# A change to a kernel

A Trainium2 kernel in raw Bass. Each change is traced through the code before it is run; then its result is given, and at the end why.

## The inputs

From the reference program:

~~~python
kernel_name = 'mk_sandwich_d2_jaxref_r8_1597f1'
~~~

The reference program's inputs, by name, type and shape:

~~~text
L0_attn_hidden_states: float32 [1, 2048, 256]
L0_attn_w_qa: float32 [192, 256]
L0_attn_q_a_ln_w: float32 [192]
L0_attn_w_qb: float32 [3072, 192]
L0_attn_w_kva: float32 [128, 256]
L0_attn_kv_a_ln_w: float32 [64]
L0_attn_w_kvb: float32 [4096, 64]
L0_attn_w_o: float32 [256, 2048]
L0_ffn_gate_weight: float32 [8, 256]
L0_ffn_gate_w: float32 [8, 176, 256]
L0_ffn_up_w: float32 [8, 176, 256]
L0_ffn_down_w: float32 [8, 256, 176]
L0_ffn_sh_gate_w: float32 [352, 256]
L0_ffn_sh_up_w: float32 [352, 256]
L0_ffn_sh_down_w: float32 [256, 352]
L1_attn_W_in: float32 [256, 256]
L1_attn_b_in: float32 [256]
L1_attn_W_gate: float32 [256, 256]
L1_attn_b_gate: float32 [256]
L1_attn_forget_lambda: float32 [256]
L1_ffn_wq_gate: int32 [704, 256]
L1_ffn_s_gate: float32 [704]
L1_ffn_wq_up: int32 [704, 256]
L1_ffn_s_up: float32 [704]
L1_ffn_wq_down: int32 [256, 704]
L1_ffn_s_down: float32 [256]
~~~

## The kernel

This version passes the check below. Parts that the changes do not touch are left out, as marked.

~~~python
from contextlib import ExitStack
import numpy as np
import concourse.bass as bass
from concourse import mybir
F32 = mybir.dt.float32
F32R = mybir.dt.float32r
BF16 = mybir.dt.bfloat16
F16 = mybir.dt.float16
I32 = mybir.dt.int32
ALU = mybir.AluOpType
ACT = mybir.ActivationFunctionType
AX = mybir.AxisListType
P = 128
T = 2048
D = 256
KD = D // P
NT = T // P
BT = 512
NB = T // BT
TPB = BT // P
H, QL, KVL, DN, DR, DV = 16, 192, 64, 128, 64, 128
DQ = KVL + DR
LAT = QL + KVL + DR
SCALE = float(DN + DR) ** -0.5
# ... lines 25 to 35 left out
class Chain:
    def __init__(self, eng, sem):
        self.eng, self.sem, self.n = eng, sem, 0
    def inc(self, ins):
        self.n += 1
        ins.then_inc(self.sem, 1)
    def wait(self):
        self.eng.wait_ge(self.sem, self.n)
def f(ap):
    return ap.bitcast(F32)
def build(nc, x, w_lat, w_qn, w_qpe, w_kn, w_v, w_o, q_ln, kv_ln, cos2, sin2, gw, wg, wu, wd, sel,
          l_in, l_gate, l_b, l_lam, qg, qu, qd, sg, su, sd, out):
    with ExitStack() as whole:
        sems = {}
        def sem(name):
            if name not in sems:
                sems[name] = whole.enter_context(nc.semaphore(name))
            return sems[name]
# ... lines 54 to 57 left out
        def sb(ctx, name, shape, dt=F32):
            return ctx.enter_context(nc.sbuf_tensor(own(name), shape, dt))
        def ps(ctx, name, shape, dt=F32):
            return ctx.enter_context(nc.psum_tensor(own(name), shape, dt))
        def phase_end():
            nums = sorted(s.num for s in sems.values())
# ... lines 64 to 68 left out
        X = sb(whole, "X", [P, NT, D])
        ident = sb(whole, "ident", [P, P])
# ... lines 71 to 77 left out
        def pool_rsqrt(pool, ch, dst, src, eps, scale=1.0):
# ... lines 79 to 81 left out
        def add_normed(dve, ch, t, y, tmp, varied="v2", read="v5"):
# ... lines 83 to 86 left out
            ch.inc(dve.scalar_tensor_tensor(out=nmr[:, t:t + 1], in0=mv[:, t, 0:1], scalar=-1.0, in1=rs[:, t:t + 1],
# ... lines 88 to 91 left out
            dve.tensor_tensor(X[:, t, :], X[:, t, :], tmp, ALU.add).then_inc(sem("v6"), 1)
        with ExitStack() as att:
            kT_hi = sb(att, "kT_hi", [P, T], F32R)
            kT_lo = sb(att, "kT_lo", [P, T], F32R)
            c_hi = sb(att, "c_hi", [P, NT, 66], F16)
            c_lo = sb(att, "c_lo", [P, NT, 66], F16)
            cqT0 = sb(att, "cqT0", [P, T])
            cqT1 = sb(att, "cqT1", [QL - P, T])
            Wq0 = sb(att, "Wq0", [P, (H + 1) * DQ])
            Wq1 = sb(att, "Wq1", [QL - P, (H + 1) * DQ])
# ... lines 102 to 105 left out
            with ExitStack() as pre:
# ... lines 107 to 110 left out
                wk = sb(pre, "wk", [P, H, KVL])
                wv = sb(pre, "wv", [P, H, KVL])
# ... lines 113 to 115 left out
                kln = sb(pre, "kln", [P, KVL])
# ... lines 117 to 128 left out
                with nc.Block() as block:
                    @block.sync
                    def _(sp):
                        for g in range(4):
                            sp.dma_start(X[:, 4 * g:4 * g + 4, :], x[:, 4 * g:4 * g + 4, :]).then_inc(sem("dma_x"), 16)
# ... lines 134 to 137 left out
                    def _(act):
# ... lines 139 to 148 left out
                        for t in range(NT):
# ... lines 150 to 153 left out
                            act.activation(xnT[:, b], pt[b][:, 0:D].rearrange("p (k n) -> p k n", k=KD), ACT.Copy).then_inc(sem("a1"), 1)
# ... lines 155 to 159 left out
                            act.activation(junk[:, 0:KVL], pl[b][:, QL:QL + KVL], ACT.Square,
                                           accum_out=ss[:, t, 1:2]).then_inc(sem("a2"), 1)
                        for j in range(H // 2):
                            act.wait_ge(sem("p5"), j + 1)
                            act.activation(Wvo_hi[0:64, j], pa[j % 2][0:64, 0:D], ACT.Copy).then_inc(sem("a3"), 1)
                            act.activation(Wvo_hi[64:128, j], pa[j % 2][64:128, D:2 * D], ACT.Copy).then_inc(sem("a3"), 1)
                    @block.gpsimd
                    def _(pool):
                        ch = Chain(pool, sem("gp"))
                        pool.memset(mhalf[:], -0.5)
                        pool.memset(ident[:], 0.0)
                        ch.inc(pool.memset(identb[:], 0.0))
                        ch.inc(pool.memset(maskb[:], 0.0))
                        pool.memset(Wq0[:, H * DQ:], 0.0)
                        pool.memset(Wq1[:, H * DQ:], 0.0)
                        pool.memset(c_hi[:, :, 64:65], 1.0)
                        pool.memset(c_hi[:, :, 65:66], 0.0)
                        ch.inc(pool.memset(c_lo[:, :, 64:66], 0.0))
                        ch.wait()
                        ch.inc(pool.affine_select(out=ident[:], in_=ident[:], compare_op=ALU.not_equal, fill=1.0, base=0,
                                                  pattern=[[-1, P]], channel_multiplier=1))
                        ch.inc(pool.affine_select(out=identb[:], in_=identb[:], compare_op=ALU.not_equal, fill=1.0, base=0,
                                                  pattern=[[-1, P]], channel_multiplier=1))
                        ch.inc(pool.affine_select(out=maskb[:], in_=maskb[:], compare_op=ALU.is_ge, fill=MASKED, base=0,
# ... lines 184 to 190 left out
                        for t in range(NT):
# ... lines 192 to 194 left out
                            ch.inc(pool.tensor_scalar(rr[:, t, 0:1], ss[:, t, 0:1], 1.0 / QL, RMS_EPS, ALU.mult, ALU.add))
                            ch.inc(pool.tensor_scalar(rr[:, t, 1:2], ss[:, t, 1:2], 1.0 / KVL, RMS_EPS, ALU.mult, ALU.add))
# ... lines 197 to 199 left out
                    def _(dve):
                        ch = Chain(dve, sem("dv"))
                        def normed(t):
                            dve.wait_ge(sem("dma_x"), 64)
                            ch.inc(dve.bn_stats(stats[:, t, :], X[:, t, :]))
# ... lines 205 to 209 left out
                            dve.tensor_scalar(xn[:, t % 2, :], X[:, t, :], mv[:, t, 0:1], rs[:, t:t + 1],
                                              ALU.subtract, ALU.mult).then_inc(sem("v2"), 1)
                        normed(0)
                        for t in range(NT):
# ... lines 214 to 223 left out
                            dve.tensor_scalar(N[:, QL:QL + KVL], L[:, QL:QL + KVL], rr[:, t, 1:2], None, ALU.mult)
                            ch.inc(dve.tensor_copy(lat[:, b, 0:DR], L[:, QL + KVL:LAT]))
# ... lines 226 to 230 left out
                            ch.inc(dve.tensor_tensor(r[:, 32:64], kp[:, 0:32], sn[:, t, 32:64], ALU.mult))
                            ch.inc(dve.tensor_tensor(lat[:, b, DR:2 * DR], kp, cs[:, t, :], ALU.mult))
                            dve.tensor_copy(c_hi[:, t, 0:KVL], N[:, QL:QL + KVL]).then_inc(sem("dv"), 1)
                            ch.n += 1
                            ch.wait()
                            dve.tensor_tensor(N[:, QL + KVL:LAT], lat[:, b, DR:2 * DR], r, ALU.add).then_inc(sem("v3"), 1)
                            ch.inc(dve.tensor_tensor(c_lo[:, t, 0:KVL], N[:, QL:QL + KVL], c_hi[:, t, 0:KVL], ALU.subtract))
                            dve.wait_ge(sem("p3"), t + 1)
                            sl = slice(t * P, (t + 1) * P)
                            dve.tensor_copy(cqT0[:, sl], pk[b][:, 0:P]).then_inc(sem("v4"), 1)
                            dve.tensor_copy(cqT1[:, sl], pk[b][0:64, P:2 * P]).then_inc(sem("v4"), 1)
                            ch.inc(dve.tensor_copy(kT_hi[:, sl], pk[b][:, 2 * P:3 * P]))
                            ch.wait()
                            dve.tensor_tensor(kT_lo[:, sl], pk[b][:, 2 * P:3 * P], f(kT_hi[:, sl]), ALU.subtract).then_inc(sem("v4"), 1)
                        dve.wait_ge(sem("dma_w3"), 16 * 9)
                        for w in (wk, wv):
                            dve.tensor_tensor(w[:], w[:], kln[:].unsqueeze(1).to_broadcast([P, H, KVL]), ALU.mult).then_inc(sem("v5"), 1)
                        q0 = Wq0[:, 0:H * DQ].rearrange("p (h d) -> p h d", h=H)
                        q1 = Wq1[:, 0:H * DQ].rearrange("p (h d) -> p h d", h=H)
                        dve.tensor_scalar(q0[:, :, KVL:DQ], wqp0[:], qln0[:], None, ALU.mult)
                        dve.tensor_scalar(q1[:, :, KVL:DQ], wqp1[:], qln1[:], None, ALU.mult)
                        for g in range(2):
                            dve.wait_ge(sem("p4"), g + 1)
                            h8 = slice(8 * g, 8 * g + 8)
                            dve.tensor_scalar(q0[:, h8, 0:KVL], pt[g][:].rearrange("p (h d) -> p h d", h=8), qln0[:], None, ALU.mult)
                            dve.tensor_scalar(q1[:, h8, 0:KVL], pl[g][0:64, :].rearrange("p (h d) -> p h d", h=8), qln1[:], None, ALU.mult)
                        for j in range(H // 2):
                            dve.wait_ge(sem("a3"), 2 * j + 2)
                            dve.tensor_tensor(Wvo_lo[0:64, j], pa[j % 2][0:64, 0:D], f(Wvo_hi[0:64, j]), ALU.subtract)
                            dve.tensor_tensor(Wvo_lo[64:128, j], pa[j % 2][64:128, D:2 * D], f(Wvo_hi[64:128, j]),
                                              ALU.subtract).then_inc(sem("v6"), 1)
                    @block.tensor
                    def _(pe):
                        def transposed(t):
# ... lines 265 to 269 left out
                            for k in range(KD):
                                m = pe.transpose(pt[t % 2][:, k * P:(k + 1) * P], xn[:, t % 2, k * P:(k + 1) * P], ident[:])
# ... lines 272 to 274 left out
                        for t in range(NT):
# ... lines 276 to 283 left out
                                m = pe.matmul(pl[b][:, 0:LAT], xnT[:, b, k, :], wl[:, k, :], start=(k == 0), stop=(k == KD - 1))
                            m.then_inc(sem("p2"), 1)
                            pe.wait_ge(sem("v3"), t + 1)
                            if t >= 2:
                                pe.wait_ge(sem("v4"), 3 * (t - 1))
                            N = latn[:, b]
                            pe.transpose(pk[b][:, 0:P], N[:, 0:P], ident[:])
                            pe.transpose(pk[b][0:64, P:2 * P], N[:, P:QL], ident[:])
                            pe.transpose(pk[b][:, 2 * P:3 * P], N[:, QL:LAT], ident[:]).then_inc(sem("p3"), 1)
                        pe.wait_ge(sem("v5"), 2)
                        pe.wait_ge(sem("v4"), 3 * NT)
                        for g in range(2):
                            for j in range(8):
                                h = 8 * g + j
                                pe.matmul(pt[g][:, j * 64:(j + 1) * 64], wqn[:, h, 0:P], wk[:, h, :], start=True, stop=True)
                                m = pe.matmul(pl[g][0:64, j * 64:(j + 1) * 64], wqn[:, h, P:QL], wk[:, h, :], start=True, stop=True)
                            m.then_inc(sem("p4"), 1)
                        for j in range(H // 2):
                            if j >= 2:
                                pe.wait_ge(sem("v6"), j - 1)
                            pair = wv[:, 2 * j:2 * j + 2, :]
                            pe.matmul(pa[j % 2][:, 0:D], pair, wo[:, 2 * j, :], start=True, stop=True)
                            pe.matmul(pa[j % 2][:, D:2 * D], pair, wo[:, 2 * j + 1, :], start=True, stop=True).then_inc(sem("p5"), 1)
# ... lines 307 to 388 stand in the diff
                            turn(0)
# ... lines 390 to 464 stand in the diff
                            ch.inc(pool.tensor_tensor(q, q, cs[:, t, :], ALU.mult))
                            ch.wait()
                            pool.tensor_tensor(q, q, r, ALU.add).then_inc(sem("roped"), 1)
# ... lines 468 to 519 stand in the diff
                with nc.Fori(0, H) as h:
                    with nc.Block() as block:
                        head(block, h, False)
                    phase_end()
            with ExitStack() as op:
                OT_hi = sb(op, "OT_hi", [P, 2, 8, P], F32R)
                OT_lo = sb(op, "OT_lo", [P, 2, 8, P], F32R)
                tmp = sb(op, "tmp", [P, 2, D])
                pt = [[ps(op, f"po{b}{k}", [P, 512]) for k in range(2)] for b in range(2)]
                py = [ps(op, f"py{b}", [P, 512]) for b in range(2)]
                with nc.Block() as block:
                    @block.tensor
                    def _(pe):
                        def turn(t):
                            for k in range(2):
                                if t >= 2:
                                    pe.wait_ge(sem("v1"), 2 * (t - 2) + k + 1)
                                for j in range(4):
                                    m = pe.transpose(pt[t % 2][k][:, j * P:(j + 1) * P], O[:, t, (4 * k + j) * P:(4 * k + j + 1) * P], ident[:])
                                m.then_inc(sem("p1"), 1)
                        turn(0)
                        for t in range(NT):
                            if t + 1 < NT:
                                turn(t + 1)
# ... lines 544 to 554 left out
                    def _(act):
                        for t in range(NT):
                            for k in range(2):
# ... lines 558 to 560 left out
                                act.activation(OT_hi[:, t % 2, 4 * k:4 * k + 4], pt[t % 2][k][:].rearrange("p (j n) -> p j n", j=4),
                                               ACT.Copy).then_inc(sem("a1"), 1)
                    @block.gpsimd
                    def _(pool):
# ... lines 565 to 569 left out
                    def _(dve):
                        ch = Chain(dve, sem("dv"))
                        def split(t):
                            for k in range(2):
                                dve.wait_ge(sem("a1"), 2 * t + k + 1)
                                dve.tensor_tensor(OT_lo[:, t % 2, 4 * k:4 * k + 4], pt[t % 2][k][:].rearrange("p (j n) -> p j n", j=4),
                                                  f(OT_hi[:, t % 2, 4 * k:4 * k + 4]), ALU.subtract).then_inc(sem("v1"), 1)
# ... lines 577 to 583 left out
        def turned_norm(xT_hi, xT_lo):
            with ExitStack() as c:
                xn = sb(c, "xn", [P, 4, D])
                pt = [ps(c, f"pt{b}", [P, 512]) for b in range(4)]
                with nc.Block() as block:
                    @block.vector
                    def _(dve):
                        ch = Chain(dve, sem("dv"))
                        def centred(t):
# ... lines 593 to 595 left out
                            dve.tensor_scalar(xn[:, t % 4, :], X[:, t, :], mv[:, t, 0:1], rs[:, t:t + 1],
                                              ALU.subtract, ALU.mult).then_inc(sem("v2"), 1)
                        def low(t):
                            dve.wait_ge(sem("a1"), t + 1)
                            sl = slice(t * P, (t + 1) * P)
                            dve.tensor_tensor(xT_lo[:, :, sl], pt[t % 4][:, 0:D].rearrange("p (k n) -> p k n", k=KD),
                                              f(xT_hi[:, :, sl]), ALU.subtract).then_inc(sem("v3"), 1)
                        for t in range(NT + 4):
                            if t < NT:
                                ch.inc(dve.bn_stats(stats[:, t, :], X[:, t, :]))
# ... lines 606 to 612 left out
                    def _(pool):
# ... lines 614 to 618 left out
                    def _(pe):
                        for t in range(NT):
# ... lines 621 to 623 left out
                            for k in range(KD):
                                m = pe.transpose(pt[t % 4][:, k * P:(k + 1) * P], xn[:, t % 4, k * P:(k + 1) * P], ident[:])
                            m.then_inc(sem("p1"), 1)
                    @block.scalar
                    def _(act):
                        for t in range(NT):
                            act.wait_ge(sem("p1"), t + 1)
                            act.activation(xT_hi[:, :, t * P:(t + 1) * P], pt[t % 4][:, 0:D].rearrange("p (k n) -> p k n", k=KD),
                                           ACT.Copy).then_inc(sem("a1"), 1)
                phase_end()
        def split_weights(parts):
            with ExitStack() as c:
                width = 1760
                raw = sb(c, "raw", [P, 2, width])
                with nc.Block() as block:
                    @block.sync
                    def _(sp):
                        for n, (src, hi, lo) in enumerate(parts):
                            if n >= 2:
                                sp.wait_ge(sem("v1"), n - 1)
                            rows, cols = hi.shape[0], hi.free_size()
# ... lines 645 to 649 left out
                    def _(act):
                        for n, (src, hi, lo) in enumerate(parts):
                            act.wait_ge(sem("dma_w" if n % 2 == 0 else "dma_w2"), 16 * (n // 2 + 1))
                            rows, cols = hi.shape[0], hi.free_size()
                            r = raw[0:rows, n % 2, 0:cols]
                            if len(hi.shape) == 3:
                                r = r.rearrange("p (a b) -> p a b", a=hi.shape[1])
                            act.activation(hi, r, ACT.Copy).then_inc(sem("a1"), 1)
                    @block.vector
                    def _(dve):
                        for n, (src, hi, lo) in enumerate(parts):
                            dve.wait_ge(sem("a1"), n + 1)
                            rows, cols = hi.shape[0], hi.free_size()
                            r = raw[0:rows, n % 2, 0:cols]
                            if len(hi.shape) == 3:
                                r = r.rearrange("p (a b) -> p a b", a=hi.shape[1])
                            dve.tensor_tensor(lo, r, f(hi), ALU.subtract).then_inc(sem("v1"), 1)
                phase_end()
        def gated_ffn(xT, wg_, wu_, wd_, n_m, rows, n_routed=0, selb=None, wT=None, g_scale=None, u_scale=None, store=False):
            with ExitStack() as c:
                sgb = sb(c, "sgb", [P, 2, BT])
                hb = sb(c, "hb", [P, 2, BT])
                h_hi = sb(c, "h_hi", [P, 3, BT], F32R)
                h_lo = sb(c, "h_lo", [P, 3, BT], F32R)
                y = sb(c, "y", [P, TPB, D])
                tmp = sb(c, "tmp", [P, 2, D])
                pG = [ps(c, f"pG{b}", [P, BT]) for b in range(2)]
                pU = [ps(c, f"pU{b}", [P, BT]) for b in range(2)]
                pW = [ps(c, f"pW{b}", [P, BT]) for b in range(2)]
# ... lines 679 to 684 left out
                with nc.Block() as block:
                    @block.tensor
                    def _(pe):
                        def up(n):
                            tb, m = divmod(n, n_m)
                            b, r, ts = n % 2, rows[m], slice(tb * BT, (tb + 1) * BT)
                            fs = slice(m * P, m * P + r)
# ... lines 692 to 705 left out
                        def down(n):
# ... lines 707 to 712 left out
                            for q in range(TPB):
                                qs_ = slice(q * P, (q + 1) * P)
                                for j, (a, w) in enumerate(((h_hi, wd_[0]), (h_hi, wd_[1]), (h_lo, wd_[0]))):
# ... lines 716 to 726 left out
                    def _(act):
                        def silu(n):
# ... lines 729 to 733 left out
                            kw = {"scale": g_scale[0:r, m:m + 1]} if g_scale is not None else {}
                            act.activation(sgb[0:r, b], pG[b][0:r, :], ACT.Silu, **kw).then_inc(sem("a1"), 1)
                        silu(0)
                        for n in range(N):
# ... lines 738 to 745 left out
                            act.activation(h_hi[0:r, n % 3], hb[0:r, b], ACT.Copy).then_inc(sem("a2"), 1)
                            if n + 1 < N:
                                silu(n + 1)
                            if m == n_m - 1:
# ... lines 750 to 752 left out
                                for k in range(2):
                                    act.activation(y[:, 2 * k:2 * k + 2, :], pY[k][:], ACT.Copy).then_inc(sem("a3"), 1)
                    @block.gpsimd
                    def _(pool):
# ... lines 757 to 761 left out
                    def _(dve):
# ... lines 763 to 783 left out
                        for n in range(N):
# ... lines 785 to 789 left out
                            dve.tensor_tensor(h_lo[0:r, n % 3], hb[0:r, b], f(h_hi[0:r, n % 3]), ALU.subtract).then_inc(sem("v3"), 1)
# ... lines 791 to 795 left out
                    if store:
                        @block.sync
                        def _(sp):
                            for tb in range(NB):
                                sp.wait_ge(sem("v6"), TPB * (tb + 1))
                                sp.dma_start(out[:, tb * TPB:(tb + 1) * TPB, :], X[:, tb * TPB:(tb + 1) * TPB, :]).then_inc(sem("dma_out"), 16)
# ... lines 802 to 804 left out
        with ExitStack() as moe:
# ... lines 806 to 819 left out
            with ExitStack() as c:
# ... lines 821 to 834 left out
                with nc.Block() as block:
                    @block.sync
                    def _(sp):
# ... lines 838 to 841 left out
                    def _(pool):
# ... lines 843 to 850 left out
                    def _(act):
                        act.wait_ge(sem("dma_w2"), 16)
                        act.activation(gw_[0][:], gwr[:], ACT.Copy).then_inc(sem("a1"), 1)
                        for tb in range(NB):
                            act.wait_ge(sem("p1"), tb + 1)
                            act.activation(lgT[:, tb * BT:(tb + 1) * BT], pg[tb % 2][0:NE, :], ACT.Copy).then_inc(sem("a2"), 1)
                        act.wait_ge(sem("v2"), 1)
                        act.activation(S[:], S[:], ACT.Exp).then_inc(sem("a3"), 1)
                        for b in range(2):
                            act.wait_ge(sem("p3"), b + 1)
                            act.activation(wT[:, b * 1024:(b + 1) * 1024], pw[b][0:3 * NE, :], ACT.Copy).then_inc(sem("a4"), 1)
                    @block.tensor
                    def _(pe):
# ... lines 864 to 883 left out
                    def _(dve):
                        ch = Chain(dve, sem("dv"))
                        def step(ins):
# ... lines 887 to 901 left out
                        dve.tensor_tensor(gw_[1][:], gwr[:], f(gw_[0][:]), ALU.subtract).then_inc(sem("v1"), 1)
# ... lines 903 to 905 left out
                        dve.tensor_tensor(S[:], L[:], over(small[:, 0, :]), ALU.subtract).then_inc(sem("v2"), 1)
# ... lines 907 to 926 left out
        with ExitStack() as lru:
# ... lines 928 to 932 left out
            with ExitStack() as c:
# ... lines 934 to 945 left out
                with nc.Block() as block:
                    @block.sync
                    def _(sp):
# ... lines 949 to 951 left out
                    def _(pe):
# ... lines 953 to 972 left out
                    def _(act):
                        act.wait_ge(sem("dma_w"), 32)
                        act.wait_ge(sem("v3"), 1)
                        act.activation(z[:, 0, :], z[:, 1, :], ACT.Exp, scale=-1.0).then_inc(sem("a2"), 1)
                        for n, (tb, e, w) in enumerate(gates):
                            act.wait_ge(sem("p1"), n + 1)
                            dst = (si, al)[w][:, e, tb * BT:(tb + 1) * BT]
                            act.activation(dst, pg[n % 4][:], ACT.Sigmoid, bias=lb[:, w, e:e + 1]).then_inc(sem("a1"), 1)
                        act.wait_ge(sem("v3"), 2)
                        act.wait_ge(sem("a1"), len(gates))
                        for e in range(KD):
                            act.activation(al[:, e, :], al[:, e, :], ACT.Exp, scale=z[:, 5, e:e + 1]).then_inc(sem("a3"), 1)
                        for e in range(KD):
                            act.wait_ge(sem("v1"), e + 1)
                            act.activation(be[:, e, :], be[:, e, :], ACT.Sqrt, bias=eps[:]).then_inc(sem("a4"), 1)
                    @block.gpsimd
                    def _(pool):
# ... lines 990 to 995 left out
                    def _(dve):
                        ch = Chain(dve, sem("dv"))
                        def step(ins):
# ... lines 999 to 1036 left out
        with ExitStack() as ffn:
# ... lines 1038 to 1043 left out
            with ExitStack() as c:
# ... lines 1045 to 1047 left out
                with nc.Block() as block:
                    @block.sync
                    def _(sp):
# ... lines 1051 to 1056 left out
                    def _(dve):
# ... lines 1058 to 1067 left out
                    def _(act):
                        for k, w in enumerate((qg_, qu_, qd_)):
                            act.wait_ge(sem("v1"), 4 if k == 2 else k + 1)
                            act.activation(w[0][:], w32[k][:], ACT.Copy).then_inc(sem("a1"), 1)
# ... lines 1072 to 1126 left out
~~~

## The check

Each version is built for the chip and then run in the instruction-level simulator with its race detector on. The run must end, and the outputs must be finite and agree with the reference within bounds. A version can fail by a data race, a semaphore race, a deadlock, NaN or inf, wrong values, a read of memory that it has not written, or a refusal by the build. The simulator fills memory that was never written with NaN and refuses most reads of bytes that still belong to an earlier tile.

## Change 1, to the kernel above

~~~diff
--- before.py
+++ after.py
@@ -307,82 +307,110 @@
                 phase_end()
             O = sb(att, "O", [P, NT, H * KVL])
             with ExitStack() as loop:
-                qs = sb(loop, "qs", [P, 2, DQ])
+                qs = sb(loop, "qs", [P, 4, DQ])
                 qt = sb(loop, "qt", [P, 2, DR])
                 qT_hi = sb(loop, "qT_hi", [P, 2, P], F32R)
                 qT_lo = sb(loop, "qT_lo", [P, 2, P], F32R)
-                pr = sb(loop, "pr", [P, 2, T])
-                pT_hi = sb(loop, "pT_hi", [P, 3, BT], F16)
-                pT_lo = sb(loop, "pT_lo", [P, 3, BT], F16)
+                pr = sb(loop, "pr", [P, 3, T])
+                pT_hi = sb(loop, "pT_hi", [P, 4, BT], F16)
+                pT_lo = sb(loop, "pT_lo", [P, 4, BT], F16)
                 cmx = sb(loop, "cmx", [P, 2, 4])
-                nmx = sb(loop, "nmx", [P, 2])
+                nmx = sb(loop, "nmx", [P, 4])
                 rl = sb(loop, "rl", [P, 2])
                 pS = [ps(loop, f"pS{b}", [P, BT]) for b in range(4)]
                 pT = [ps(loop, f"pT{b}", [P, BT]) for b in range(2)]
                 pO = ps(loop, "pO", [P, BT])
                 pQ = ps(loop, "pQ", [P, BT])
-                chunks = [[(c, min(4, i % NT + 1 - 4 * c)) for c in range(i % NT // 4 + 1)] for i in range(NT + 1)]
-                first = [sum(len(chunks[j]) for j in range(i)) for i in range(NT + 1)]
-                ahead = 3
+                order = [t for k in range(NT // 2) for t in (NT - 1 - k, k)]
+                tile_at = lambda p: order[p % NT]
+                chunk = [(p, c, min(4, tile_at(p) + 1 - 4 * c)) for p in range(NT + 1) for c in range(tile_at(p) // 4 + 1)]
+                first = [next(n for n, k in enumerate(chunk) if k[0] == p) for p in range(NT + 1)] + [len(chunk)]
+                n_chunks = first[NT]
+                LEAD = first[1]
+                LAG = 2
+                QLEAD = 3
+                plan = []
+                behind = 0
+                for p in range(1, NT + 1):
+                    n = first[p + 1] - first[p]
+                    for k in range(n):
+                        plan.append(("scores", first[p] + k))
+                        last = k == n - 1
+                        if last:
+                            plan.append(("turn", p + 1))
+                        for _ in range(min(n, 2) if last else int(k < n - 2)):
+                            plan.append(("probs", behind))
+                            if behind >= LAG:
+                                plan.append(("values", behind - LAG))
+                            behind += 1
+                    plan.append(("project", p + QLEAD))
+                assert behind == n_chunks
+                plan += [("values", n_chunks - LAG + k) for k in range(LAG)]
                 def head(block, h, lead):
-                    begun = {} if lead else {"projected": 3, "q_copied": 3, "roped": 3, "q_turned": 2, "q_hi": 2, "q_lo": 2,
-                                             "scored": 1, "maximum": 1, "exped": 1}
+                    begun = {} if lead else {"projected": 1 + QLEAD, "q_copied": 1 + QLEAD, "roped": 1 + QLEAD, "q_turned": 2,
+                                             "q_hi": 2, "q_lo": 2, "scored": LEAD, "maximum": 1}
                     def done(eng, name, item):
                         n = item + 1 - begun.get(name, 0)
                         if n > 0:
                             eng.wait_ge(sem(name), n)
                     @block.tensor
                     def _(pe):
-                        def project(i):
-                            if i >= 1:
-                                done(pe, "q_hi", i - 1)
-                                done(pe, "q_lo", i - 1)
-                            sl = slice(i % NT * P, (i % NT + 1) * P)
-                            ws = slice(0, DQ) if lead else bass.ds((h + i // NT) * DQ, DQ)
+                        def project(p):
+                            turned = p - QLEAD + 1 if p > QLEAD else p - 1
+                            if turned >= 0:
+                                done(pe, "q_hi", turned)
+                                done(pe, "q_lo", turned)
+                            if p >= 1:
+                                done(pe, "q_copied", p - 1)
+                            t = tile_at(p)
+                            sl = slice(t * P, (t + 1) * P)
+                            ws = slice(0, DQ) if lead else bass.ds((h + p // NT) * DQ, DQ)
                             pe.matmul(pQ[:, 0:DQ], cqT0[:, sl], Wq0[:, ws], start=True, stop=False)
                             pe.matmul(pQ[:, 0:DQ], cqT1[:, sl], Wq1[:, ws], start=False, stop=True).then_inc(sem("projected"), 1)
-                        def turn(i):
-                            done(pe, "roped", i)
-                            pe.transpose(pQ[:, P:2 * P], qs[:, i % 2, :], ident[:]).then_inc(sem("q_turned"), 1)
-                        def scores(i, c, n):
-                            at = first[i] + c
+                        def turn(p):
+                            done(pe, "roped", p)
+                            if p >= 1:
+                                done(pe, "q_copied", p + QLEAD - 1 if p > 1 else p)
+                            pe.transpose(pQ[:, P:2 * P], qs[:, p % 4, :], ident[:]).then_inc(sem("q_turned"), 1)
+                        def scores(at):
+                            p, c, n = chunk[at]
                             if c == 0:
-                                done(pe, "q_hi", i)
-                                done(pe, "q_lo", i)
+                                done(pe, "q_hi", p)
+                                done(pe, "q_lo", p)
                             if at >= 4:
                                 done(pe, "exped", at - 4)
                             w = max(256, n * P)
                             o, ks = pS[at % 4][:, 0:w], slice(c * BT, c * BT + w)
-                            pe.matmul(o, qT_hi[:, i % 2], kT_hi[:, ks], start=True, stop=False)
-                            pe.matmul(o, qT_hi[:, i % 2], kT_lo[:, ks], start=False, stop=False)
-                            if c == len(chunks[i]) - 1:
+                            pe.matmul(o, qT_hi[:, p % 2], kT_hi[:, ks], start=True, stop=False)
+                            pe.matmul(o, qT_hi[:, p % 2], kT_lo[:, ks], start=False, stop=False)
+                            if c == tile_at(p) // 4:
                                 pe.matmul(pS[at % 4][:, (n - 1) * P:n * P], identb[:], maskb[:], start=False, stop=False,
                                           skip_group_check=True)
-                            pe.matmul(o, qT_lo[:, i % 2], kT_hi[:, ks], start=False, stop=True).then_inc(sem("scored"), 1)
-                        def turn_probs(i, c, n):
-                            at = first[i] + c
+                            pe.matmul(o, qT_lo[:, p % 2], kT_hi[:, ks], start=False, stop=True).then_inc(sem("scored"), 1)
+                        def probs(at):
+                            p, c, n = chunk[at]
                             done(pe, "exped", at)
                             if at >= 2:
                                 done(pe, "p_hi", at - 2)
                                 done(pe, "p_lo", at - 2)
                             for k in range(n):
                                 m = pe.transpose(pT[at % 2][:, k * P:(k + 1) * P],
-                                                 pr[:, i % 2, (4 * c + k) * P:(4 * c + k + 1) * P], ident[:])
+                                                 pr[:, p % 3, (4 * c + k) * P:(4 * c + k + 1) * P], ident[:])
                             m.then_inc(sem("p_turned"), 1)
-                        def values(i, c, n):
-                            at = first[i] + c
+                        def values(at):
+                            p, c, n = chunk[at]
                             done(pe, "p_hi", at)
                             done(pe, "p_lo", at)
-                            if c == 0 and i >= 1:
-                                done(pe, "o_out", i - 1)
+                            if c == 0 and p >= 1:
+                                done(pe, "o_out", p - 1)
                             o = pO[:, 0:KVL + 1]
                             for k in range(n):
                                 ks = slice(k * P, (k + 1) * P)
                                 j = 4 * c + k
-                                hi, lo = pT_hi[:, at % 3, ks], pT_lo[:, at % 3, ks]
+                                hi, lo = pT_hi[:, at % 4, ks], pT_lo[:, at % 4, ks]
                                 pe.matmul(o, hi, c_hi[:, j, 0:KVL + 1], start=(j == 0), stop=False)
                                 pe.matmul(o, hi, c_lo[:, j, 0:KVL + 1], start=False, stop=False)
-                                m = pe.matmul(o, lo, c_hi[:, j, 0:KVL + 1], start=False, stop=(j == i))
+                                m = pe.matmul(o, lo, c_hi[:, j, 0:KVL + 1], start=False, stop=(j == tile_at(p)))
                             m.then_inc(sem("valued"), 1)
                         if lead:
                             project(0)
@@ -390,75 +418,72 @@
                             project(1)
                             turn(1)
                             project(2)
-                            scores(0, *chunks[0][0])
+                            project(3)
+                            for at in range(LEAD):
+                                scores(at)
                             return
-                        late = None
-                        for i in range(NT):
-                            nxt, own_ = chunks[i + 1], chunks[i]
-                            scores(i + 1, *nxt[0])
-                            if late:
-                                values(*late)
-                            for k in range(1, 4):
-                                if k < len(nxt):
-                                    scores(i + 1, *nxt[k])
-                                if k - 1 < min(2, len(own_)):
-                                    turn_probs(i, *own_[k - 1])
-                            turn(i + 2)
-                            for k in range(len(own_) - 1):
-                                values(i, *own_[k])
-                                if k + 2 < len(own_):
-                                    turn_probs(i, *own_[k + 2])
-                            project(i + ahead)
-                            late = (i, *own_[-1])
-                        values(*late)
+                        for step, at in plan:
+                            {"project": project, "turn": turn, "scores": scores, "probs": probs, "values": values}[step](at)
                     @block.scalar
                     def _(act):
-                        def q_out(i):
-                            done(act, "projected", i)
-                            if i >= 2:
-                                done(act, "q_turned", i - 2)
-                            act.activation(qs[:, i % 2], pQ[:, 0:DQ], ACT.Copy, scale=SCALE).then_inc(sem("q_copied"), 1)
-                        def q_hi(i):
-                            done(act, "q_turned", i)
-                            act.activation(qT_hi[:, i % 2], pQ[:, P:2 * P], ACT.Copy).then_inc(sem("q_hi"), 1)
-                        def exps(i, c, n):
-                            at = first[i] + c
+                        def q_out(p):
+                            done(act, "projected", p)
+                            if p >= 4:
+                                done(act, "q_turned", p - 4)
+                            act.activation(qs[:, p % 4], pQ[:, 0:DQ], ACT.Copy, scale=SCALE).then_inc(sem("q_copied"), 1)
+                        def q_hi(p):
+                            done(act, "q_turned", p)
+                            act.activation(qT_hi[:, p % 2], pQ[:, P:2 * P], ACT.Copy).then_inc(sem("q_hi"), 1)
+                        def exp(at):
+                            p, c, n = chunk[at]
                             if c == 0:
-                                done(act, "maximum", i)
-                                if i >= 2:
-                                    done(act, "p_turned", first[i - 1] - 1)
-                            act.activation(pr[:, i % 2, c * BT:c * BT + n * P], pS[at % 4][:, 0:n * P], ACT.Exp,
-                                           bias=nmx[:, i % 2:i % 2 + 1]).then_inc(sem("exped"), 1)
-                        def p_hi(i, c, n):
-                            at = first[i] + c
+                                done(act, "maximum", p)
+                                if p >= 3:
+                                    done(act, "p_turned", first[p - 2] - 1)
+                            act.activation(pr[:, p % 3, c * BT:c * BT + n * P], pS[at % 4][:, 0:n * P], ACT.Exp,
+                                           bias=nmx[:, p % 4:p % 4 + 1]).then_inc(sem("exped"), 1)
+                        def p_hi(at):
+                            n = chunk[at][2]
                             done(act, "p_turned", at)
-                            if at >= 3:
-                                done(act, "valued", at - 3)
-                            act.activation(pT_hi[:, at % 3, 0:n * P], pT[at % 2][:, 0:n * P], ACT.Copy).then_inc(sem("p_hi"), 1)
+                            if at >= 4:
+                                done(act, "valued", at - 4)
+                            act.activation(pT_hi[:, at % 4, 0:n * P], pT[at % 2][:, 0:n * P], ACT.Copy).then_inc(sem("p_hi"), 1)
                         if lead:
                             q_out(0)
                             q_hi(0)
                             q_out(1)
                             q_hi(1)
                             q_out(2)
-                            exps(0, *chunks[0][0])
+                            q_out(3)
                             return
-                        for i in range(NT):
-                            for c in chunks[i][:2]:
-                                p_hi(i, *c)
-                            q_hi(i + 2)
-                            for k in range(4):
-                                if k < len(chunks[i + 1]):
-                                    exps(i + 1, *chunks[i + 1][k])
-                                if k + 2 < len(chunks[i]):
-                                    p_hi(i, *chunks[i][k + 2])
-                            q_out(i + ahead)
+                        exped = 0
+                        scored = LEAD
+                        for step, at in plan:
+                            if step == "scores":
+                                while exped <= at - 4:
+                                    exp(exped)
+                                    exped += 1
+                                if at + 1 in first and at + 1 > scored:
+                                    scored = at + 1
+                            elif step == "turn":
+                                q_hi(at)
+                            elif step == "probs":
+                                while exped <= at:
+                                    exp(exped)
+                                    exped += 1
+                                p_hi(at)
+                                for _ in range(2):
+                                    if exped < min(scored, n_chunks):
+                                        exp(exped)
+                                        exped += 1
+                            elif step == "project":
+                                q_out(at)
                     @block.gpsimd
                     def _(pool):
                         ch = Chain(pool, sem("gp"))
-                        for i in range(0, ahead) if lead else range(ahead, NT + ahead):
-                            done(pool, "q_copied", i)
-                            q, r, t = qs[:, i % 2, KVL:DQ], qt[:, i % 2], i % NT
+                        for p in range(0, 1 + QLEAD) if lead else range(1 + QLEAD, NT + 1 + QLEAD):
+                            done(pool, "q_copied", p)
+                            q, r, t = qs[:, p % 4, KVL:DQ], qt[:, p % 2], tile_at(p)
                             ch.inc(pool.tensor_tensor(r[:, 0:32], q[:, 32:64], sn[:, t, 0:32], ALU.mult))
                             ch.inc(pool.tensor_tensor(r[:, 32:64], q[:, 0:32], sn[:, t, 32:64], ALU.mult))
                             ch.wait()
@@ -468,52 +493,56 @@
                     @block.vector
                     def _(dve):
                         ch = Chain(dve, sem("dv"))
-                        def q_lo(i):
-                            done(dve, "q_hi", i)
-                            dve.tensor_tensor(qT_lo[:, i % 2], pQ[:, P:2 * P], f(qT_hi[:, i % 2]), ALU.subtract).then_inc(sem("q_lo"), 1)
-                        def maximum(i, c, n):
-                            at, n_c = first[i] + c, len(chunks[i])
-                            if c == 0 and i >= 2:
-                                done(dve, "exped", first[i - 1] - 1)
+                        def q_lo(p):
+                            done(dve, "q_hi", p)
+                            dve.tensor_tensor(qT_lo[:, p % 2], pQ[:, P:2 * P], f(qT_hi[:, p % 2]), ALU.subtract).then_inc(sem("q_lo"), 1)
+                        def maximum(at):
+                            p, c, n = chunk[at]
+                            n_c = tile_at(p) // 4 + 1
+                            if c == 0 and p >= 4:
+                                done(dve, "exped", first[p - 3] - 1)
                             done(dve, "scored", at)
-                            whole_ = nmx[:, i % 2:i % 2 + 1]
+                            whole_ = nmx[:, p % 4:p % 4 + 1]
                             if n_c == 1:
                                 dve.tensor_reduce(whole_, pS[at % 4][:, 0:n * P], AX.X, ALU.max, negate=True).then_inc(sem("maximum"), 1)
                                 return
-                            ch.inc(dve.tensor_reduce(cmx[:, i % 2, c:c + 1], pS[at % 4][:, 0:n * P], AX.X, ALU.max))
+                            ch.inc(dve.tensor_reduce(cmx[:, p % 2, c:c + 1], pS[at % 4][:, 0:n * P], AX.X, ALU.max))
                             if c == n_c - 1:
                                 ch.wait()
-                                dve.tensor_reduce(whole_, cmx[:, i % 2, 0:n_c], AX.X, ALU.max, negate=True).then_inc(sem("maximum"), 1)
-                        def p_lo(i, c, n):
-                            at = first[i] + c
+                                dve.tensor_reduce(whole_, cmx[:, p % 2, 0:n_c], AX.X, ALU.max, negate=True).then_inc(sem("maximum"), 1)
+                        def p_lo(at):
+                            n = chunk[at][2]
                             done(dve, "p_hi", at)
-                            dve.tensor_tensor(pT_lo[:, at % 3, 0:n * P], pT[at % 2][:, 0:n * P], pT_hi[:, at % 3, 0:n * P],
+                            dve.tensor_tensor(pT_lo[:, at % 4, 0:n * P], pT[at % 2][:, 0:n * P], pT_hi[:, at % 4, 0:n * P],
                                               ALU.subtract).then_inc(sem("p_lo"), 1)
-                        def o_out(i):
-                            done(dve, "valued", first[i] + len(chunks[i]) - 1)
-                            ch.inc(dve.reciprocal(rl[:, i % 2:i % 2 + 1], pO[:, KVL:KVL + 1]))
+                        def o_out(p):
+                            done(dve, "valued", first[p + 1] - 1)
+                            ch.inc(dve.reciprocal(rl[:, p % 2:p % 2 + 1], pO[:, KVL:KVL + 1]))
                             ch.wait()
-                            dve.tensor_scalar(O[:, i, bass.ds(h * KVL, KVL)], pO[:, 0:KVL], rl[:, i % 2:i % 2 + 1], None,
+                            dve.tensor_scalar(O[:, tile_at(p), bass.ds(h * KVL, KVL)], pO[:, 0:KVL], rl[:, p % 2:p % 2 + 1], None,
                                               ALU.mult).then_inc(sem("o_out"), 1)
                         if lead:
                             q_lo(0)
                             q_lo(1)
-                            maximum(0, *chunks[0][0])
+                            for at in range(LEAD):
+                                maximum(at)
                             return
-                        for i in range(NT):
-                            nxt, own_ = chunks[i + 1], chunks[i]
-                            maximum(i + 1, *nxt[0])
-                            if i >= 1:
-                                o_out(i - 1)
-                            for k in range(1, 4):
-                                if k < len(nxt):
-                                    maximum(i + 1, *nxt[k])
-                                if k - 1 < min(2, len(own_)):
-                                    p_lo(i, *own_[k - 1])
-                            q_lo(i + 2)
-                            for c in own_[2:]:
-                                p_lo(i, *c)
-                        o_out(NT - 1)
+                        turned = None
+                        for step, at in plan:
+                            if step != "values" and turned is not None:
+                                p_lo(turned)
+                                turned = None
+                            if step == "scores":
+                                maximum(at)
+                            elif step == "turn":
+                                q_lo(at)
+                            elif step == "probs":
+                                turned = at
+                            elif step == "values" and at + 1 in first:
+                                o_out(chunk[at][0])
+                            if step == "values" and turned is not None:
+                                p_lo(turned)
+                                turned = None
                 with nc.Block() as block:
                     head(block, 0, True)
                 phase_end()
~~~

### Trace

1. Hunks in order.
- Buffers: `qs` goes 2→4 slots, `pr` 2→3, `pT_hi`/`pT_lo` 3→4, `nmx` 2→4 columns. PSUM stays at 4 `pS`, 2 `pT`, `pO`, `pQ`.
- Schedule: `order`, `tile_at`, `chunk`, `first`, `LEAD`, `LAG`, `QLEAD = 3` and `plan` replace `chunks` and `ahead`.
- `begun`: new counts for `projected`, `q_copied`, `roped`, `scored`; `exped` is dropped.
- PE: `project`, `turn`, `scores`, `probs`, `values` get new waits and slots. The lead gains `project(3)` and `LEAD` scores.
- ACT: `q_out`, `q_hi`, `exp`, `p_hi`. The lead loses its exponential and gains `q_out(3)`.
- Pool: the range is 0..3 in the lead, 4..19 in the loop.
- DVE: `q_lo`, `maximum`, `p_lo`, `o_out` follow the plan.

2. Schedule numbers. `order` = 15,0,14,1,13,2,12,3,11,4,10,5,9,6,8,7. Chunk counts are 4,1,4,1,4,1,4,1,3,2,3,2,3,2,3,2, which sum to 40, and then 4 for p=16. `first` = 0,4,5,9,10,14,15,19,20,23,25,28,30,33,35,38,40,44. So `n_chunks` = 40 and `LEAD` = 4. Each p emits n probs (n=1: one; n≥2: n-2 plus 2), so `behind` ends at 44-4 = 40 and the assert holds.

3. Slots across heads. 40 % 4 = 0, so scores 40..43 land in the `pS` slots that chunks 0..3 of the next head read. 16 % 4 = 0 and 16 % 2 = 0 suit `qs`, `nmx` and `qT_*`. `pr` has p % 3 and 16 % 3 = 1, but `exped < min(scored, n_chunks)` keeps exponentials of p=16 out of the iteration. That closes.

4. Space. Growth is `pr` 8192 bytes, `pT_*` 2048, `qs` 1024 and `nmx` 8, about 11 KB. The visible large tensors, in KiB, are X 16, kT 16, c about 4, cqT 16, Wq about 17 and O 64, and the loop's own come to roughly 37. `Wvo_*` and the tables have left-out declarations, so no exact total can be formed. Nothing printed points past the 208 KiB.

5. The lead on PE. With `lead` true, `begun` is empty, so `done(eng, name, item)` waits for item+1. The order is `project(0)`, `turn(0)`, `project(1)`, `turn(1)`, `project(2)`, `project(3)`, then the scores.
- `project(0)`: turned = -1, no wait. ACT `q_out(0)` waits projected≥1 and sets q_copied=1. Pool ropes, roped=1.
- `turn(0)`: roped≥1, q_turned=1. ACT `q_hi(0)` sets q_hi=1, DVE sets q_lo=1.
- `project(1)`: turned = 0, q_hi≥1, q_lo≥1, q_copied≥1. All are met.
- `turn(1)`: roped≥2, and q_copied item 1, so ≥2. `q_out(1)` needs only projected≥2. This is met.
- `project(2)`: turned = 1, q_hi≥2, q_lo≥2, q_copied≥2. `q_hi(1)` and `q_lo(1)` supply them.

6. Does `project(3)` in the lead have its increments? `turned = p - QLEAD + 1 if p > QLEAD else p - 1`. With p=3 and QLEAD=3, `3 > 3` is false, so turned = 2. `done(pe, "q_hi", 2)` is then a wait for q_hi≥3.
- The ACT lead list is `q_out(0)`, `q_hi(0)`, `q_out(1)`, `q_hi(1)`, `q_out(2)`, `q_out(3)`, then `return`. It calls `q_hi` twice, so q_hi ends at 2.
- DVE calls `q_lo(0)` and `q_lo(1)`, so q_lo ends at 2.
- `q_hi(2)` would itself need `turn(2)`, which exists only in `plan`, after the lead block.

Might the count start above zero? In the print, `q_hi` appears by name only in `head`, and the lead is its first block. No other printed increment reaches it. PE stops for good at this wait.

7. The others behind it. ACT `q_out(3)` waits projected≥4, while PE has issued projections 0, 1 and 2, so it stays at 3. Pool at p=3 waits q_copied≥4 and gets 3. DVE `maximum(0)` waits scored≥1, and the scores come after `project(3)`. All four engines are blocked on every schedule.

8. The loop body, on its own. For p=1 the plan gives scores 4, turn 2, probs 0, project 4. `turn(2)` does `done(pe, "q_copied", p + QLEAD - 1 if p > 1 else p)`; the conditional takes the whole sum, so item 4. With `begun` 4 that is n = 5-4 = 1. q_copied reaches 1 only through `q_out(4)`, which waits projected≥1, which `project(4)` gives. PE issues `project(4)` later than `turn(2)` in the same stream. This is a second cycle, so the loop would stop in its first iteration too.

9. `exp` and `pS`. Scores 4 needs exped≥1. ACT at that step runs exp 0, whose `maximum` item 0 is covered by `begun` 1. Scores 5 asks for exped item 1, and ACT's `while exped <= at - 4` supplies it. This closes.

10. `pr` with 3 slots. `exp` at c=0, p≥3 waits p_turned item `first[p-2]-1`, the last chunk of p-3, which had the same slot. For p=3 that is item 4-1 = 3. In the plan, probs 3 falls under p=2, before scores 9. ACT reaches exp 5 (p=3 begins at first[3]=9, so exp 9) later than that. This closes.

11. `pT_*` with 4 slots. `p_hi(at)` waits valued at-4. The plan puts values at-2 right after probs at, so values at-4 precedes probs at. DVE delays `p_lo(turned)` past `o_out` on a `values` step. `o_out(p)` then waits on values already fed by p_lo of at-2. This closes.

12. `nmx` with 4 columns. `maximum` at p≥4 waits exped `first[p-3]-1`, the last exponential of p-4. This closes.

13. Weighing. The first failure is the wait in `project(3)` of the lead block: q_hi≥3 where only two increments exist. It holds on every schedule and precedes any scores. The loop's `turn(2)` wait on q_copied is a second certain stop behind it. The slot accesses checked are covered. The forecast is a hang in the lead block.

Verdict before the run: it deadlocks (chance of passing: 2 in 100).

### Result

The version deadlocked.

~~~text
DeadlockException: Deadlock detected!
simulate(): machine quiescent with 15 timeline(s) still parked — deadlock:
  Core 0: PE waits for ACT, ACT waits for PE.
  The program has branches, so an instruction said to be still to come may never run.
  Core 0: PE is stuck at I-1163 (EventSemaphore, just before kernel.py:368): q_hi (Sem130) is 2 and must be >= 3. ACT I-2396 (Activation, kernel.
~~~

## Trying a fix

Steps 6 and 7 found this. The message's PE wait, `q_hi` 2 against 3, is step 6's `project(3)`; its cut ACT text fits step 7. The repair must name the latest preceding turn there, and the latest preceding projection in `turn`, `p + QLEAD - 2`.

~~~diff
--- before.py
+++ after.py
@@ -357,5 +357,5 @@
                     def _(pe):
                         def project(p):
-                            turned = p - QLEAD + 1 if p > QLEAD else p - 1
+                            turned = p - QLEAD + 1 if p >= QLEAD else p - 1
                             if turned >= 0:
                                 done(pe, "q_hi", turned)
@@ -371,5 +371,5 @@
                             done(pe, "roped", p)
                             if p >= 1:
-                                done(pe, "q_copied", p + QLEAD - 1 if p > 1 else p)
+                                done(pe, "q_copied", p + QLEAD - 2 if p > 1 else p)
                             pe.transpose(pQ[:, P:2 * P], qs[:, p % 4, :], ident[:]).then_inc(sem("q_turned"), 1)
                         def scores(at):
~~~

`project(3)` now waits for turn 1, which the lead supplies. `turn(2)` asks for copy 3, already in `begun`, and each later `turn(p)` asks for copy p+1, whose projection precedes it. `project(p)` still waits for the readers of turn p-2, so `pQ` stays guarded. No buffer grows. The risk is a race or a cycle in the main plan that the lead's stop hid; the counts of the plan, followed through all 40 chunks, show none. Chance of passing: 90 in 100.

The patched version passed the check.

The run confirms the two edits together in the simulator; neither was tried alone, and the patched version was not run on a chip. The patch cures the fault. Each changed index now names the latest earlier turn or projection in `pQ` whose readers must be done, so no needed order is lost, and the deeper buffers and the new plan all stay. For p=1 the wait in `turn` is redundant, since `roped` for item 1 already implies that copy.

## Why change 1 failed

The deciding rule comes from the code: an in-order PE stream cannot pass a wait whose increment depends on its own later instruction. A chip would hang too; the Trainium skill names unsatisfiable semaphore waits as a cause of hangs. Before the change, projections and turns alternated from `project(1)` on: `project(i)` waited for the readers of turn i-1, and `roped` for item i implied the copy that `turn(i)` needed.

The trace in hindsight. The forecast of a deadlock was right, and steps 6 and 7 decided it. Step 8's second cycle is real in the code, but the failing run stopped before reaching it.

Step 9 is false in "ACT's `while exped <= at - 4` supplies it": exp 1 is run by `for _ in range(2)` after `p_hi(0)`, before the plan's scores 5, so that `while` finds nothing to do. Step 10 names "exp 5" where exp 9 is meant: chunk 5 is p=2, and p=3 starts at 9, as its own bracket says. Its conclusion holds for exp 9.

Step 4 rested on left-out declarations; the pass of the patched version, with the same buffers, settles the space doubt for the build.

To carry over. When a software pipeline's lead distance grows, evaluate each conditional wait index at the boundary trip in both the lead block and the first loop trip. Check that its increment does not depend on a later instruction of the waiting engine.
